# Finer hand-offs at the two ends of a hand-synchronised attention and gated-FFN kernel: first input load by channel halves, last block's layer norms, transposes, down projection and stores by tile or pair

A Trainium2 kernel in raw Bass, reviewed for correctness before it was run.

## The reference

~~~python
import numpy as np
import jax
import jax.numpy as jnp
def _softmax(x, axis=-1):
    return jax.nn.softmax(x, axis=axis)
def _gelu(x):
    return jax.nn.gelu(x, approximate=True)
def _silu(x):
    return jax.nn.silu(x)
def _sigmoid(x):
    return jax.nn.sigmoid(x)
def _layernorm(x, axis=-1, eps=1e-05):
    m = jnp.mean(x, axis=axis, keepdims=True)
    v = jnp.var(x, axis=axis, keepdims=True)
    return (x - m) / jnp.sqrt(v + eps)
def _scatter_add(tgt, idx, src, axis=0):
    return tgt.at[idx].add(src)
def _segment_sum(src, seg, n):
    return jax.ops.segment_sum(src, seg, n)
kernel_name = 'mk_seq_postln_d1_jaxref_r4_d13f98'
def setup_inputs(seed: int=0):
    np.random.seed(seed)
    _w = jnp.asarray
    def _L0_attn_setup():
        import jax, jax.numpy as jnp
        import numpy as np
        NUM_HEADS = 32
        EPS = 1e-15
        key = jax.random.key(seed)
        k1, k2, k3, k4 = jax.random.split(key, 4)
        B, N, C = (8, 1024, 256)
        x = jax.random.normal(k1, (B, N, C), dtype=jnp.float32)
        qkv_weight = jax.random.normal(k2, (3 * C, C), dtype=jnp.float32) * C ** (-0.5)
        proj_weight = jax.random.normal(k3, (C, C), dtype=jnp.float32) * C ** (-0.5)
        proj_bias = jax.random.normal(k4, (C,), dtype=jnp.float32) * 0.01
        return {'x': x, 'qkv_weight': qkv_weight, 'proj_weight': proj_weight, 'proj_bias': proj_bias}
    _L0_attn_in = _L0_attn_setup()
    def _L0_ffn_setup():
        import jax, jax.numpy as jnp
        import numpy as np
        DIM = 256
        HIDDEN = 768
        SCALE = 1.0 / 127.0
        def _dequant(w_int, dtype):
            return w_int.astype(dtype) * jnp.asarray(SCALE, dtype)
        key = jax.random.key(seed)
        k_x, k_g, k_u, k_d = jax.random.split(key, 4)
        x = jax.random.normal(k_x, (4, 512, DIM), dtype=jnp.float32)
        w_gate = jax.random.randint(k_g, (HIDDEN, DIM), -127, 128, dtype=jnp.int32)
        w_up = jax.random.randint(k_u, (HIDDEN, DIM), -127, 128, dtype=jnp.int32)
        w_down = jax.random.randint(k_d, (DIM, HIDDEN), -127, 128, dtype=jnp.int32)
        return {'x': x, 'w_gate': w_gate, 'w_up': w_up, 'w_down': w_down}
    _L0_ffn_in = _L0_ffn_setup()
    _d = {'L0_attn_x': _L0_attn_in['x'], 'L0_attn_qkv_weight': _L0_attn_in['qkv_weight'], 'L0_attn_proj_weight': _L0_attn_in['proj_weight'], 'L0_attn_proj_bias': _L0_attn_in['proj_bias'], 'L0_ffn_w_gate': _L0_ffn_in['w_gate'], 'L0_ffn_w_up': _L0_ffn_in['w_up'], 'L0_ffn_w_down': _L0_ffn_in['w_down']}
    _x0 = _d['L0_attn_x']
    _d['L0_attn_x'] = jax.random.normal(jax.random.fold_in(jax.random.key(seed), 1), (16, 512, 256), dtype=_x0.dtype)
    del _x0
    return _d
def reference(L0_attn_x, L0_attn_qkv_weight, L0_attn_proj_weight, L0_attn_proj_bias, L0_ffn_w_gate, L0_ffn_w_up, L0_ffn_w_down):
    def _L0_attn_ref(x, qkv_weight, proj_weight, proj_bias):
        import jax, jax.numpy as jnp
        import numpy as np
        NUM_HEADS = 32
        EPS = 1e-15
        B, N, C = x.shape
        H = NUM_HEADS
        D = C // H
        qkv = jax.nn.relu(jnp.einsum('bnc,oc->bno', x, qkv_weight))
        qkv = qkv.reshape(B, N, 3, H, D)
        q, k, v = (qkv[:, :, 0], qkv[:, :, 1], qkv[:, :, 2])
        v_pad = jnp.concatenate([v, jnp.ones((B, N, H, 1), dtype=v.dtype)], axis=-1)
        vk = jnp.einsum('bnhe,bnhd->bhed', v_pad.astype(jnp.float32), k.astype(jnp.float32))
        vk_q = jnp.einsum('bhed,bnhd->bnhe', vk, q.astype(jnp.float32))
        proj_input = (vk_q[..., :D] / (vk_q[..., D:] + EPS)).astype(qkv.dtype)
        proj_input = proj_input.reshape(B, N, C)
        y = jnp.einsum('bnc,oc->bno', proj_input, proj_weight) + proj_bias
        return y
    def _L0_ffn_ref(x, w_gate, w_up, w_down):
        import jax, jax.numpy as jnp
        import numpy as np
        DIM = 256
        HIDDEN = 768
        SCALE = 1.0 / 127.0
        def _dequant(w_int, dtype):
            return w_int.astype(dtype) * jnp.asarray(SCALE, dtype)
        wg = _dequant(w_gate, x.dtype)
        wu = _dequant(w_up, x.dtype)
        wd = _dequant(w_down, x.dtype)
        gate = jnp.einsum('bsd,hd->bsh', x, wg)
        up = jnp.einsum('bsd,hd->bsh', x, wu)
        h = jax.nn.silu(gate) * up
        return jnp.einsum('bsh,dh->bsd', h, wd)
    x = L0_attn_x
    x = _layernorm(x + _L0_attn_ref(x, L0_attn_qkv_weight, L0_attn_proj_weight, L0_attn_proj_bias), axis=-1)
    x = _layernorm(x + _L0_ffn_ref(x, L0_ffn_w_gate, L0_ffn_w_up, L0_ffn_w_down), axis=-1)
    return x
_drawn_inputs = setup_inputs
def setup_inputs(seed=0):
    import zlib
    import numpy as np
    out = dict(_drawn_inputs(seed))
    spreads = {}
    factors = {'L0_attn_proj_bias': 4.639}
    for name, (base, spread) in spreads.items():
        noise = np.random.default_rng([zlib.crc32(name.encode()), seed]).standard_normal(out[name].shape)
        drawn = base * np.exp(spread * noise) if base else spread * noise
        out[name] = jnp.asarray(drawn.astype(out[name].dtype))
    for name, factor in factors.items():
        out[name] = (out[name] * factor).astype(out[name].dtype)
    return out
~~~

## The kernel before

This version passed the check below.

~~~python
from contextlib import ExitStack
import numpy as np
import concourse.bass as bass
from concourse import mybir
FP32 = mybir.dt.float32
FP32R = mybir.dt.float32r
INT32 = mybir.dt.int32
ALU = mybir.AluOpType
ACT = mybir.ActivationFunctionType
AX = mybir.AxisListType
P = 128
NB, TB = 16, 512
C = 256
HEADS, HD = 32, 8
HID = 768
KC = C // P
HH = HEADS // KC
NT = TB // P
NH = HID // P
BANK = 512
VW = P + 2
NW = P + HH
DEN_EPS = 1e-15
LN_EPS = 1e-5
WSCALE = float(np.float32(1.0 / 127.0))
class Stage:
    def __init__(self, sem, step=1):
        self.sem, self.step = sem, step
    def done(self, instruction):
        return instruction.then_inc(self.sem, self.step)
    def wait(self, engine, b):
        if not isinstance(b, int) or b >= 0:
            engine.wait_ge(self.sem, (b + 1) * self.step)
def build(nc, x, xT, q_w, kv_w, proj_w, bias, gate_w, up_w, down_w, shape_consts, out):
    ctx = ExitStack()
    with ctx:
        def sb(name, shape, dt=FP32):
            return ctx.enter_context(nc.sbuf_tensor(name, shape, dt))
        def stage(name, step=1):
            return Stage(ctx.enter_context(nc.semaphore(name)), step)
        def stages(name, n):
            return [stage(f"{name}{k}") for k in range(n)]
        consts = sb("consts", [P, 2 * P + HH])
        ident = consts[:, 0:P]
        hblock = consts[:, P:2 * P]
        hcol = consts[:, 2 * P:]
        bias_sb = sb("bias_sb", [P, C])
        ones_col = sb("ones_col", [P, 1])
        wq_raw, wkv_raw = sb("wq_raw", [P, KC, C]), sb("wkv_raw", [P, KC, 2 * C])
        wp_raw = sb("wp_raw", [P, KC, C])
        wg_raw = sb("wg_raw", [P, KC, HID], INT32)
        wu_raw = sb("wu_raw", [P, KC, HID], INT32)
        wd_raw = sb("wd_raw", [P, NH, C], INT32)
        wq_hi, wq_lo = sb("wq_hi", [P, KC, C], FP32R), sb("wq_lo", [P, KC, C], FP32R)
        wkv_hi, wkv_lo = sb("wkv_hi", [P, KC, 2 * C], FP32R), sb("wkv_lo", [P, KC, 2 * C], FP32R)
        wp_hi, wp_lo = sb("wp_hi", [P, KC, C], FP32R), sb("wp_lo", [P, KC, C], FP32R)
        wg_hi, wg_lo = sb("wg_hi", [P, KC, HID], FP32R), sb("wg_lo", [P, KC, HID], FP32R)
        wu_hi, wu_lo = sb("wu_hi", [P, KC, HID], FP32R), sb("wu_lo", [P, KC, HID], FP32R)
        wd_hi, wd_lo = sb("wd_hi", [P, NH, C], FP32R), sb("wd_lo", [P, NH, C], FP32R)
        lo_squares = sb("lo_squares", [P, 3])
        lo_flag = sb("lo_flag", [1, 1])
        xT_raw = sb("xT_raw", [P, KC, TB])
        xT_hi, xT_lo = sb("xT_hi", [P, KC, TB], FP32R), sb("xT_lo", [P, KC, TB], FP32R)
        x_raw = sb("x_raw", [P, NT * C])
        xb = sb("xb", [P, NT * C])
        qT, qT_first = sb("qT", [P, KC, TB]), sb("qT_first", [P, KC, TB])
        kv = sb("kv", [P, NT, 2 * KC, VW])
        vk = sb("vk", [P, KC, NW])
        den = sb("den", [P, NT, HEADS])
        rden = sb("rden", [P, NT, HEADS])
        att = sb("att", [P, NT, C])
        attT_hi, attT_lo = sb("attT_hi", [P, KC, TB], FP32R), sb("attT_lo", [P, KC, TB], FP32R)
        r1 = sb("r1", [P, NT, C])
        st1, mv1 = sb("st1", [P, NT, 6]), sb("mv1", [P, NT, 2])
        ve1, rstd1 = sb("ve1", [P, NT]), sb("rstd1", [P, NT])
        x1, x1_last = sb("x1", [P, NT, C]), sb("x1_last", [P, NT, C])
        x1T_hi, x1T_lo = sb("x1T_hi", [P, KC, TB], FP32R), sb("x1T_lo", [P, KC, TB], FP32R)
        silu = sb("silu", [P, 2, TB])
        h = sb("h", [P, NH, TB])
        lo_junk = h[:].rearrange("p j t -> p (j t)")[:, 0:KC * HID]
        h_hi, h_lo = sb("h_hi", [P, NH, TB], FP32R), sb("h_lo", [P, NH, TB], FP32R)
        r2 = sb("r2", [P, NT, C])
        st2, mv2 = sb("st2", [P, NT, 6]), sb("mv2", [P, NT, 2])
        ve2, rstd2 = sb("ve2", [P, NT]), sb("rstd2", [P, NT])
        out_sb, out_last = sb("out_sb", [P, NT, C]), sb("out_last", [P, NT, C])
        minus_half, ln_eps = sb("minus_half", [P, NT]), sb("ln_eps", [P, NT])
        gate_ps = [ctx.enter_context(nc.psum_tensor(f"gate_ps{n}", [P, BANK], FP32)) for n in range(2)]
        up_ps = [ctx.enter_context(nc.psum_tensor(f"up_ps{n}", [P, BANK], FP32)) for n in range(2)]
        abcd = ctx.enter_context(nc.psum_tensor("abcd_ps", [P, 4, BANK], FP32))
        A, B, CC, D = (abcd[:, n, :] for n in range(4))
        num_ps = abcd[:, :, 0:KC * NW].rearrange("p t (k n) -> p t k n", k=KC)
        wq_in, wkv_in, wp_in, wg_in, wu_in, wd_in = (stage(f"{n}_in", 16) for n in ("wq", "wkv", "wp", "wg", "wu", "wd"))
        consts_in, bias_in = stage("consts_in", 16), stage("bias_in", 16)
        wq_hi_ok, wq_lo_ok, wkv_hi_ok, wkv_lo_ok = (stage(f"{n}_ok") for n in ("wq_hi", "wq_lo", "wkv_hi", "wkv_lo"))
        w_hi_ok, wp_lo_ok, ffn_lo_ok = stage("w_hi_ok"), stage("wp_lo_ok"), stages("ffn_lo_ok", 3)
        squares_ok, flag_mm, flag_ok = stages("squares_ok", 3), stage("flag_mm"), stage("flag_ok")
        ones_ok, pool_consts_ok = stage("ones_ok"), stage("pool_consts_ok")
        xT_in, x_in, stored = stage("xT_in", 16), stage("x_in", 16), stage("stored", 16)
        xT_hi_ok, xT_lo_ok, xb_ok = stage("xT_hi_ok"), stage("xT_lo_ok"), stage("xb_ok")
        q_mm, q_ok = stages("q_mm", KC), stages("q_ok", KC)
        kv_mm, kv_ok = stages("kv_mm", NT), stages("kv_ok", NT)
        vk_mm, ksum_ok, vk_ok = stage("vk_mm"), stage("ksum_ok"), stage("vk_ok")
        num_mm, den_ok, rden_ok, att_ok = stage("num_mm"), stage("den_ok"), stage("rden_ok"), stage("att_ok")
        attT_mm, attT_hi_ok, attT_lo_ok = stages("attT_mm", KC), stages("attT_hi_ok", KC), stages("attT_lo_ok", KC)
        proj_mm, r1_ok = stages("proj_mm", 2), stages("r1_ok", 2)
        st1_ok, mv1_ok, ve1_ok, rstd1_ok, x1_ok = (stage(f"{n}_ok") for n in ("st1", "mv1", "ve1", "rstd1", "x1"))
        x1T_mm, x1T_hi_ok, x1T_lo_ok = stages("x1T_mm", KC), stages("x1T_hi_ok", KC), stages("x1T_lo_ok", KC)
        gate_mm, up_mm = stages("gate_mm", NH), stages("up_mm", NH)
        silu_ok, h_ok = stages("silu_ok", NH), stages("h_ok", NH)
        h_hi_ok, h_lo_ok = stages("h_hi_ok", NH), stages("h_lo_ok", NH)
        down_mm, r2_ok = stages("down_mm", 2), stages("r2_ok", 2)
        st2_ok, mv2_ok, ve2_ok, rstd2_ok, out_ok = (stage(f"{n}_ok") for n in ("st2", "mv2", "ve2", "rstd2", "out"))
        st2_pair, mv2_pair, ve2_pair = stages("st2_pair", 2), stages("mv2_pair", 2), stages("ve2_pair", 2)
        rstd2_pair, out_pair = stages("rstd2_pair", 2), stages("out_pair", 2)
        def f32(tile):
            return tile.bitcast(FP32)
        block = ctx.enter_context(nc.Block())
        @block.sync
        def _(sp):
            def load_xT(b):
                xT_lo_ok.wait(sp, b - 1)
                xT_in.done(sp.dma_start(xT_raw[:], xT[b]))
            def step(n):
                any_n = not isinstance(n, int)
                if any_n or n + 1 < NB:
                    load_xT(n + 1)
                if any_n or n >= 2:
                    out_ok.wait(sp, n - 2)
                    stored.done(sp.dma_start(out[n - 2], out_sb[:].rearrange("p t c -> p (t c)")))
                    stored.wait(sp, n - 2)
                if any_n or n < NB:
                    xb_ok.wait(sp, n - 1)
                    x_in.done(sp.dma_start(x_raw[:], x[n]))
            load_xT(0)
            wq_in.done(sp.dma_start(wq_raw[:], q_w))
            wkv_in.done(sp.dma_start(wkv_raw[:], kv_w))
            consts_in.done(sp.dma_start(consts[:], shape_consts))
            x_in.done(sp.dma_start(x_raw[:], x[0]))
            bias_in.done(sp.dma_start(bias_sb[:], bias.partition_broadcast(P)))
            wp_in.done(sp.dma_start(wp_raw[:], proj_w))
            load_xT(1)
            wg_in.done(sp.dma_start(wg_raw[:], gate_w))
            wu_in.done(sp.dma_start(wu_raw[:], up_w))
            wd_in.done(sp.dma_start(wd_raw[:], down_w))
            step(1)
            with sp.Fori(2, NB - 1) as n:
                step(n)
            step(NB - 1)
            step(NB)
            for n in range(2):
                out_pair[n].wait(sp, 0)
                halves = slice(n * 2 * C, (n + 1) * 2 * C)
                stored.done(sp.dma_start(out[NB - 1][:, halves],
                                         out_last[:, 2 * n:2 * n + 2, :].rearrange("p t c -> p (t c)")))
            sp.wait_ge(stored.sem, 16 * (NB + 1))
        @block.gpsimd
        def _(pool):
            nc.gpsimd.memset(ln_eps[:], LN_EPS)
            pool_consts_ok.done(nc.gpsimd.memset(minus_half[:], -0.5))
            def rstd(b, mv, mv_ok, ve, ve_ok, rs, rs_ok, tiles=slice(0, NT)):
                mv_ok.wait(pool, b)
                ve_ok.done(nc.gpsimd.tensor_tensor(ve[:, tiles], mv[:, tiles, 1], ln_eps[:, tiles], ALU.add))
                ve_ok.wait(pool, b)
                rs_ok.done(nc.gpsimd.tensor_tensor(rs[:, tiles], ve[:, tiles], minus_half[:, tiles], ALU.pow))
            def rstd_1(b):
                rstd(b, mv1, mv1_ok, ve1, ve1_ok, rstd1, rstd1_ok)
            def rstd_2(b):
                rstd(b, mv2, mv2_ok, ve2, ve2_ok, rstd2, rstd2_ok)
            def xT_lo_of(b):
                xT_hi_ok.wait(pool, b)
                xT_lo_ok.done(nc.gpsimd.tensor_tensor(xT_lo[:], xT_raw[:], f32(xT_hi[:]), ALU.subtract))
            def xb_of(b):
                x_in.wait(pool, b)
                r1_ok[1].wait(pool, b - 1)
                xb_ok.done(nc.gpsimd.tensor_tensor(
                    xb[:].rearrange("p (t c) -> p t c", t=NT), x_raw[:].rearrange("p (t c) -> p t c", t=NT),
                    bias_sb[:].unsqueeze(1).to_broadcast([P, NT, C]), ALU.add))
            wq_hi_ok.wait(pool, 0)
            wq_lo_ok.done(nc.gpsimd.tensor_tensor(wq_lo[:], wq_raw[:], f32(wq_hi[:]), ALU.subtract))
            pool_consts_ok.wait(pool, 0)
            bias_in.wait(pool, 0)
            xb_of(0)
            rstd_1(0)
            with pool.Fori(1, NB - 1) as i:
                xT_lo_of(i + 1)
                xb_of(i)
                rstd_1(i)
                rstd_2(i - 1)
            xb_of(NB - 1)
            rstd_1(NB - 1)
            rstd_2(NB - 2)
            for n in range(2):
                rstd(0, mv2, mv2_pair[n], ve2, ve2_pair[n], rstd2, rstd2_pair[n], slice(2 * n, 2 * n + 2))
        @block.scalar
        def _(act):
            def relu(dst, src, ok):
                ok.done(nc.scalar.activation(dst, src, ACT.Relu))
            def rounded(dst, src, ok):
                ok.done(nc.scalar.activation(dst, src, ACT.Copy))
            def silu_of(b, *blocks):
                for j in blocks:
                    gate_mm[j].wait(act, b)
                    silu_ok[j].done(nc.scalar.activation(silu[:, j % 2, :], gate_ps[j % 2][:], ACT.Silu, scale=WSCALE))
            def h_hi_of(b, *blocks):
                for j in blocks:
                    h_ok[j].wait(act, b)
                    rounded(h_hi[:, j, :], h[:, j, :], h_hi_ok[j])
            def xT_hi_of(b):
                xT_in.wait(act, b)
                kv_mm[NT - 1].wait(act, b - 1)
                rounded(xT_hi[:], xT_raw[:], xT_hi_ok)
            def q_relu(b, banks=(CC, D), dst=qT):
                for k in range(KC):
                    q_mm[k].wait(act, b)
                    relu(dst[:, k, :], banks[k], q_ok[k])
            def kv_relu(t, b, bank):
                kv_mm[t].wait(act, b)
                relu(kv[:, t, :, 0:P], bank.rearrange("p (n c) -> p n c", c=P), kv_ok[t])
            def T_hi_of(b, T_mm, T_hi, T_hi_ok, banks):
                for k in range(KC):
                    T_mm[k].wait(act, b)
                    rounded(T_hi[:, k, :], banks[k], T_hi_ok[k])
            def attT_hi_of(b):
                T_hi_of(b, attT_mm, attT_hi, attT_hi_ok, (A, B))
            def x1T_hi_of(b, banks=(CC, D)):
                T_hi_of(b, x1T_mm, x1T_hi, x1T_hi_ok, banks)
            nc.scalar.preload_act_table(ACT.Silu)
            wq_in.wait(act, 0)
            rounded(wq_hi[:], wq_raw[:], wq_hi_ok)
            wkv_in.wait(act, 0)
            rounded(wkv_hi[:], wkv_raw[:], wkv_hi_ok)
            q_relu(0, dst=qT_first)
            for t in range(NT):
                kv_relu(t, 0, (A, B)[t % 2])
            xT_hi_of(1)
            q_relu(1, (gate_ps[0][:], gate_ps[1][:]))
            kv_relu(0, 1, up_ps[0][:])
            kv_relu(1, 1, up_ps[1][:])
            attT_hi_of(0)
            kv_relu(2, 1, gate_ps[0][:])
            kv_relu(3, 1, gate_ps[1][:])
            for n, lo in enumerate((wg_lo, wu_lo, wd_lo)):
                ffn_lo_ok[n].wait(act, 0)
                if n:
                    squares_ok[n - 1].wait(act, 0)
                squares_ok[n].done(nc.scalar.activation(
                    lo_junk, f32(lo[:]).rearrange("p a b -> p (a b)"), ACT.Square, accum_out=lo_squares[:, n:n + 1]))
            x1T_hi_of(0, (gate_ps[1][:], up_ps[1][:]))
            def step(i, qkv=True):
                silu_of(i - 1, 0)
                if qkv:
                    xT_hi_of(i + 1)
                h_hi_of(i - 1, 0)
                silu_of(i - 1, 1)
                h_hi_of(i - 1, 1)
                silu_of(i - 1, 2, 3)
                h_hi_of(i - 1, 2, 3)
                attT_hi_of(i)
                silu_of(i - 1, 4, 5)
                h_hi_of(i - 1, 4, 5)
                if qkv:
                    q_relu(i + 1)
                    kv_relu(0, i + 1, A)
                    kv_relu(1, i + 1, B)
                x1T_hi_of(i)
                if qkv:
                    kv_relu(2, i + 1, A)
                    kv_relu(3, i + 1, B)
            with act.Fori(1, NB - 1) as i:
                step(i)
            step(NB - 1, qkv=False)
            silu_of(NB - 1, 0)
            for j in range(NH):
                if j + 1 < NH:
                    silu_of(NB - 1, j + 1)
                h_hi_of(NB - 1, j)
        @block.vector
        def _(dve):
            def rounded(hi, raw, ok, n=0):
                ok.done(nc.vector.tensor_copy(hi, raw))
                ok.wait(dve, n)
            def minus_hi(lo, raw, hi):
                return nc.vector.tensor_tensor(lo, raw, f32(hi), ALU.subtract)
            def h_of(b, *blocks):
                for j in blocks:
                    silu_ok[j].wait(dve, b)
                    up_mm[j].wait(dve, b)
                    h_ok[j].done(nc.vector.scalar_tensor_tensor(
                        out=h[:, j, :], in0=up_ps[j % 2][:], scalar=WSCALE, in1=silu[:, j % 2, :],
                        op0=ALU.mult, op1=ALU.mult))
            def h_lo_of(b, *blocks):
                for j in blocks:
                    h_hi_ok[j].wait(dve, b)
                    h_lo_ok[j].done(minus_hi(h_lo[:, j, :], h[:, j, :], h_hi[:, j, :]))
            def xT_lo_of(b):
                xT_hi_ok.wait(dve, b)
                xT_lo_ok.done(minus_hi(xT_lo[:], xT_raw[:], xT_hi[:]))
            def vk_of(b):
                vk_mm.wait(dve, b)
                vkv = A[:, 0:KC * VW].rearrange("p (k n) -> p k n", k=KC)
                nc.vector.tensor_tensor(vk[:, :, 0:P], vkv[:, :, 0:P],
                                        hblock.unsqueeze(1).to_broadcast([P, KC, P]), ALU.mult)
                vk_ok.done(nc.vector.tensor_tensor(vk[:, :, P:NW], vkv[:, :, P:P + 1].to_broadcast([P, KC, HH]),
                                                   hcol.unsqueeze(1).to_broadcast([P, KC, HH]), ALU.mult))
            def att_of(b):
                num_mm.wait(dve, b)
                den_ok.done(nc.vector.tensor_scalar(
                    den[:].rearrange("p t (k n) -> p t k n", k=KC), num_ps[:, :, :, P:NW], DEN_EPS, None, ALU.add))
                den_ok.wait(dve, b)
                rden_ok.done(nc.vector.reciprocal(rden[:], den[:]))
                rden_ok.wait(dve, b)
                for t in range(NT):
                    last = nc.vector.tensor_tensor(
                        att[:, t, :].rearrange("p (k n e) -> p k n e", k=KC, e=HD),
                        num_ps[:, t, :, 0:P].rearrange("p k (n e) -> p k n e", e=HD),
                        rden[:, t, :].rearrange("p (k n) -> p k n", k=KC).unsqueeze(3).to_broadcast([P, KC, HH, HD]),
                        ALU.mult)
                att_ok.done(last)
            def T_lo_of(b, T_hi_ok, T_lo_ok, T_hi, T_lo, banks):
                for k in range(KC):
                    T_hi_ok[k].wait(dve, b)
                    T_lo_ok[k].done(minus_hi(T_lo[:, k, :], banks[k], T_hi[:, k, :]))
            def attT_lo_of(b):
                T_lo_of(b, attT_hi_ok, attT_lo_ok, attT_hi, attT_lo, (A, B))
            def x1T_lo_of(b, banks=(CC, D)):
                T_lo_of(b, x1T_hi_ok, x1T_lo_ok, x1T_hi, x1T_lo, banks)
            def pair(tile, n):
                return tile[:, 2 * n:2 * n + 2, :].rearrange("p t c -> p (t c)")
            def stats(st, r, n, ok=None):
                for t in (2 * n, 2 * n + 1):
                    last = nc.vector.bn_stats(st[:, t, :], r[:, t, :])
                if ok:
                    ok.done(last)
            def aggregated(st, mv, ok, tiles=range(NT)):
                for t in tiles:
                    last = nc.vector.bn_aggr(mv[:, t, :], st[:, t, :])
                ok.done(last)
            def r1_of(b):
                xb_ok.wait(dve, b)
                for n in range(2):
                    proj_mm[n].wait(dve, b)
                    r1_ok[n].done(nc.vector.tensor_tensor(pair(r1, n), (CC, D)[n],
                                                          xb[:, n * 2 * C:(n + 1) * 2 * C], ALU.add))
                    r1_ok[n].wait(dve, b)
                    stats(st1, r1, n, st1_ok if n else None)
            def r2_add(b, n, x1_of_b):
                down_mm[n].wait(dve, b)
                r2_ok[n].done(nc.vector.scalar_tensor_tensor(
                    out=pair(r2, n), in0=(A, B)[n], scalar=WSCALE, in1=pair(x1_of_b, n), op0=ALU.mult, op1=ALU.add))
            def normed(dst, r, mv, rs, ok, tiles=range(NT)):
                for t in tiles:
                    last = nc.vector.tensor_scalar(dst[:, t, :], r[:, t, :], mv[:, t, 0:1], rs[:, t:t + 1],
                                                   ALU.subtract, ALU.mult)
                ok.done(last)
            def x1_of(b, dst):
                rstd1_ok.wait(dve, b)
                normed(dst, r1, mv1, rstd1, x1_ok)
            def out_of(b):
                rstd2_ok.wait(dve, b)
                normed(out_sb, r2, mv2, rstd2, out_ok)
            xT_in.wait(dve, 0)
            xT_hi_ok.done(nc.vector.tensor_copy(xT_hi[:], xT_raw[:]))
            xT_lo_of(0)
            wkv_hi_ok.wait(dve, 0)
            wkv_lo_ok.done(minus_hi(wkv_lo[:], wkv_raw[:], wkv_hi[:]))
            nc.vector.memset(kv[:, :, :, P:VW], 1.0)
            ones_ok.done(nc.vector.memset(ones_col[:], 1.0))
            wp_in.wait(dve, 0)
            rounded(wp_hi[:], wp_raw[:], w_hi_ok, 0)
            wp_lo_ok.done(minus_hi(wp_lo[:], wp_raw[:], wp_hi[:]))
            wg_in.wait(dve, 0)
            rounded(wg_hi[:], wg_raw[:], w_hi_ok, 1)
            ffn_lo_ok[0].done(minus_hi(wg_lo[:], wg_raw[:], wg_hi[:]))
            xT_lo_of(1)
            consts_in.wait(dve, 0)
            vk_of(0)
            wu_in.wait(dve, 0)
            rounded(wu_hi[:], wu_raw[:], w_hi_ok, 2)
            ffn_lo_ok[1].done(minus_hi(wu_lo[:], wu_raw[:], wu_hi[:]))
            att_of(0)
            attT_lo_of(0)
            wd_in.wait(dve, 0)
            rounded(wd_hi[:], wd_raw[:], w_hi_ok, 3)
            ffn_lo_ok[2].done(minus_hi(wd_lo[:], wd_raw[:], wd_hi[:]))
            r1_of(0)
            st1_ok.wait(dve, 0)
            aggregated(st1, mv1, mv1_ok)
            vk_of(1)
            x1_of(0, x1)
            flag_mm.wait(dve, 0)
            flag_ok.done(nc.vector.reduce_sum(lo_flag[:], up_ps[0][0:1, 0:3], AX.X))
            x1T_lo_of(0, (gate_ps[1][:], up_ps[1][:]))
            def second_part(i):
                h_of(i - 1, 2, 3)
                h_lo_of(i - 1, 2, 3)
                attT_lo_of(i)
                h_of(i - 1, 4, 5)
                h_lo_of(i - 1, 4, 5)
                r1_of(i)
                st1_ok.wait(dve, i)
                r2_add(i - 1, 0, x1)
                aggregated(st1, mv1, mv1_ok)
                r2_ok[0].wait(dve, i - 1)
                stats(st2, r2, 0)
                r2_add(i - 1, 1, x1)
                r2_ok[1].wait(dve, i - 1)
                stats(st2, r2, 1, st2_ok)
                st2_ok.wait(dve, i - 1)
                x1_of(i, x1)
                aggregated(st2, mv2, mv2_ok)
                out_of(i - 1)
                x1T_lo_of(i)
            att_of(1)
            for j in range(2):
                h_of(0, j)
                h_lo_of(0, j)
            second_part(1)
            with dve.Fori(2, NB - 1) as i:
                h_of(i - 1, 0)
                h_lo_of(i - 1, 0)
                vk_of(i)
                h_of(i - 1, 1)
                h_lo_of(i - 1, 1)
                att_of(i)
                second_part(i)
            i = NB - 1
            h_of(i - 1, 0)
            h_lo_of(i - 1, 0)
            vk_of(i)
            h_of(i - 1, 1)
            h_lo_of(i - 1, 1)
            att_of(i)
            h_of(i - 1, 2, 3)
            h_lo_of(i - 1, 2, 3)
            attT_lo_of(i)
            h_of(i - 1, 4, 5)
            h_lo_of(i - 1, 4, 5)
            r1_of(i)
            st1_ok.wait(dve, i)
            aggregated(st1, mv1, mv1_ok)
            x1_of(i, x1_last)
            r2_add(i - 1, 0, x1)
            x1T_lo_of(i)
            r2_ok[0].wait(dve, i - 1)
            stats(st2, r2, 0)
            r2_add(i - 1, 1, x1)
            r2_ok[1].wait(dve, i - 1)
            stats(st2, r2, 1, st2_ok)
            st2_ok.wait(dve, i - 1)
            aggregated(st2, mv2, mv2_ok)
            i = NB
            h_of(i - 1, 0, 1)
            stored.wait(dve, i - 3)
            out_of(i - 2)
            for j in range(NH):
                if j >= 1 and j + 1 < NH:
                    h_of(i - 1, j + 1)
                h_lo_of(i - 1, j)
            for n in range(2):
                tiles = range(2 * n, 2 * n + 2)
                r2_add(i - 1, n, x1_last)
                r2_ok[n].wait(dve, i - 1)
                stats(st2, r2, n, st2_pair[n])
                st2_pair[n].wait(dve, 0)
                aggregated(st2, mv2, mv2_pair[n], tiles)
            for n in range(2):
                rstd2_pair[n].wait(dve, 0)
                normed(out_last, r2, mv2, rstd2, out_pair[n], range(2 * n, 2 * n + 2))
        @block.tensor
        def _(pe):
            mm = nc.tensor.matmul
            flag = pe.alloc_register("ffn_weights_need_lo")
            def add_up(dst, pairs, start=True, stop=True):
                for n, (lhsT, rhs) in enumerate(pairs):
                    last = mm(dst, lhsT, rhs, start=start and n == 0, stop=stop and n == len(pairs) - 1)
                return last
            def q_of(b, banks=(CC, D), free=None):
                for k in range(KC):
                    o = slice(k * P, (k + 1) * P)
                    if free:
                        free[k].wait(pe, b - 1)
                    add_up(banks[k], [(wq_hi[:, c, o], xt[:, c, :]) for c in range(KC) for xt in (xT_hi, xT_lo)],
                           stop=False)
                    if isinstance(b, int) and b == 0 and k == 0:
                        wq_lo_ok.wait(pe, 0)
                    q_mm[k].done(add_up(banks[k], [(wq_lo[:, c, o], xT_hi[:, c, :]) for c in range(KC)], start=False))
            def kv_of(t, b, bank):
                tok = slice(t * P, (t + 1) * P)
                kv_mm[t].done(add_up(bank, [p for c in range(KC) for p in (
                    (xT_lo[:, c, tok], wkv_hi[:, c, :]),
                    (xT_hi[:, c, tok], wkv_hi[:, c, :]),
                    (xT_hi[:, c, tok], wkv_lo[:, c, :]))]))
            def vk_of(b):
                kv_ok[NT - 1].wait(pe, b)
                for k in range(KC):
                    vk_mm_last = add_up(A[:, k * VW:(k + 1) * VW],
                                        [(kv[:, t, k, 0:P], kv[:, t, KC + k, :]) for t in range(NT)])
                vk_mm.done(vk_mm_last)
            def num_of(b, q=qT):
                vk_ok.wait(pe, b)
                q_ok[KC - 1].wait(pe, b)
                for t in range(NT):
                    for k in range(KC):
                        last = mm(abcd[:, t, k * NW:(k + 1) * NW], q[:, k, t * P:(t + 1) * P], vk[:, k, :],
                                  start=True, stop=True)
                num_mm.done(last)
            def transposed(src, banks, mms):
                for k in range(KC):
                    for t in range(NT):
                        last = nc.tensor.transpose(banks[k][:, t * P:(t + 1) * P], src[:, t, k * P:(k + 1) * P], ident)
                    mms[k].done(last)
            def attT_of(b):
                att_ok.wait(pe, b)
                transposed(att, (A, B), attT_mm)
            def x1T_of(b, src, banks=(CC, D)):
                x1_ok.wait(pe, b)
                transposed(src, banks, x1T_mm)
            def proj_of(b):
                attT_lo_ok[KC - 1].wait(pe, b)
                for t in range(NT):
                    tok = slice(t * P, (t + 1) * P)
                    last = add_up((CC, D)[t // 2][:, (t % 2) * C:(t % 2 + 1) * C], [p for c in range(KC) for p in (
                        (attT_lo[:, c, tok], wp_hi[:, c, :]),
                        (attT_hi[:, c, tok], wp_hi[:, c, :]),
                        (attT_hi[:, c, tok], wp_lo[:, c, :]))])
                    if t % 2:
                        proj_mm[t // 2].done(last)
            def gate_up(b, *blocks):
                for j in blocks:
                    if j == 0:
                        x1T_lo_ok[KC - 1].wait(pe, b)
                    if j >= 2:
                        h_ok[j - 2].wait(pe, b)
                    o = slice(j * P, (j + 1) * P)
                    gate_hi, up_hi, gate_lo, up_lo = (
                        [(w[:, c, o], x1T[:, c, :]) for c in range(KC) for x1T in (x1T_hi, x1T_lo)]
                        for w in (wg_hi, wu_hi, wg_lo, wu_lo))
                    gate, up = gate_ps[j % 2][:], up_ps[j % 2][:]
                    add_up(gate, gate_hi[:-1], stop=False)
                    add_up(up, up_hi[:-1], stop=False)
                    with pe.If_ne(flag, 0):
                        add_up(gate, gate_lo, start=False, stop=False)
                        add_up(up, up_lo, start=False, stop=False)
                    gate_mm[j].done(add_up(gate, gate_hi[-1:], start=False))
                    up_mm[j].done(add_up(up, up_hi[-1:], start=False))
            def down_of(b, tiles=range(NT)):
                for t in tiles:
                    tok = slice(t * P, (t + 1) * P)
                    dst = (A, B)[t // 2][:, (t % 2) * C:(t % 2 + 1) * C]
                    for j in range(NH):
                        if t == 0:
                            h_lo_ok[j].wait(pe, b)
                        if j == NH - 1:
                            with pe.If_ne(flag, 0):
                                add_up(dst, [(part[:, jj, tok], wd_lo[:, jj, :]) for jj in range(NH)
                                             for part in (h_hi, h_lo)], start=False, stop=False)
                        last = add_up(dst, [(h_hi[:, j, tok], wd_hi[:, j, :]), (h_lo[:, j, tok], wd_hi[:, j, :])],
                                      start=j == 0, stop=j == NH - 1)
                    if t % 2:
                        down_mm[t // 2].done(last)
            def last_part(i):
                down_of(i - 1)
                xT_lo_ok.wait(pe, i + 1)
                q_of(i + 1, free=r1_ok)
                for t in range(2):
                    r2_ok[t].wait(pe, i - 1)
                    kv_of(t, i + 1, (A, B)[t])
                q_ok[KC - 1].wait(pe, i + 1)
                x1T_of(i, x1)
                for t in range(2, NT):
                    kv_ok[t - 2].wait(pe, i + 1)
                    kv_of(t, i + 1, (A, B)[t % 2])
            def first_part(i):
                gate_up(i - 1, 0)
                vk_of(i)
                gate_up(i - 1, 1)
                num_of(i)
            def middle_part(i):
                gate_up(i - 1, 2, 3)
                attT_of(i)
                gate_up(i - 1, 4, 5)
                proj_of(i)
            wq_hi_ok.wait(pe, 0)
            xT_lo_ok.wait(pe, 0)
            q_of(0)
            wkv_lo_ok.wait(pe, 0)
            for t in range(NT):
                kv_ok[t % 2].wait(pe, 0 if t >= 2 else -1)
                kv_of(t, 0, (A, B)[t % 2])
            ones_ok.wait(pe, 0)
            vk_of(0)
            xT_lo_ok.wait(pe, 1)
            q_of(1, (gate_ps[0][:], gate_ps[1][:]))
            num_of(0, qT_first)
            kv_of(0, 1, up_ps[0][:])
            kv_of(1, 1, up_ps[1][:])
            consts_in.wait(pe, 0)
            attT_of(0)
            for t in range(2, NT):
                q_ok[t - 2].wait(pe, 1)
                kv_of(t, 1, gate_ps[t - 2][:])
            wp_lo_ok.wait(pe, 0)
            proj_of(0)
            vk_of(1)
            r1_ok[1].wait(pe, 0)
            num_of(1)
            squares_ok[2].wait(pe, 0)
            flag_mm.done(mm(up_ps[0][0:1, 0:3], ones_col[:], lo_squares[:], start=True, stop=True))
            x1T_of(0, x1, (gate_ps[1][:], up_ps[1][:]))
            flag_ok.wait(pe, 0)
            pe.reg_load(flag, lo_flag[:].bitcast(INT32))
            gate_up(0, 0, 1)
            middle_part(1)
            last_part(1)
            with pe.Fori(2, NB - 1) as i:
                first_part(i)
                middle_part(i)
                last_part(i)
            i = NB - 1
            first_part(i)
            middle_part(i)
            down_of(i - 1, range(0, NT - 1))
            x1T_of(i, x1_last)
            down_of(i - 1, range(NT - 1, NT))
            gate_up(i, *range(NH))
            r2_ok[1].wait(pe, i - 1)
            down_of(i)
def kernel(L0_attn_x, L0_attn_qkv_weight, L0_attn_proj_weight, L0_attn_proj_bias,
           L0_ffn_w_gate, L0_ffn_w_up, L0_ffn_w_down):
    import concourse.bacc as bacc
    from concourse.bass_utils import run_bass_kernel_spmd
    def blocks(w):
        w = np.asarray(w)
        return np.ascontiguousarray(w.T.reshape(w.shape[1] // P, P, w.shape[0]).transpose(1, 0, 2))
    x = np.ascontiguousarray(np.asarray(L0_attn_x))
    head = np.arange(P) // HD
    arrays = {
        "x_tok": x.reshape(NB, P, NT * C),
        "x_chan": np.ascontiguousarray(x.reshape(NB, P, NT, KC, P).transpose(0, 4, 3, 2, 1)).reshape(NB, P, KC, TB),
        "w_q": blocks(np.asarray(L0_attn_qkv_weight)[:C]),
        "w_kv": blocks(np.asarray(L0_attn_qkv_weight)[C:]),
        "w_proj": blocks(L0_attn_proj_weight),
        "b_proj": np.asarray(L0_attn_proj_bias),
        "w_gate": blocks(L0_ffn_w_gate),
        "w_up": blocks(L0_ffn_w_up),
        "w_down": blocks(L0_ffn_w_down),
        "shape_consts": np.concatenate([np.eye(P), head[:, None] == head[None, :], head[:, None] == np.arange(HH)],
                                       axis=1).astype(np.float32),
    }
    nc = bacc.Bacc("TRN2", target_bir_lowering=False, num_devices=1)
    args = [nc.dram_tensor(n, a.shape, mybir.dt.from_np(a.dtype), kind="ExternalInput").ap() for n, a in arrays.items()]
    out = nc.dram_tensor("out", (NB, P, NT * C), FP32, kind="ExternalOutput").ap()
    build(nc, *args, out)
    result = run_bass_kernel_spmd(nc, [arrays], core_ids=[0])
    return result.results[0]["out"].reshape(x.shape)
~~~

## The change

The change shortens the pipeline's ramp-up and drain. The first block's transposed input is loaded, rounded and split one channel half at a time, so the first query matmuls can start once half the data has landed. In the last block, the first layer norm and its transposes proceed by pairs of token tiles. The last down projection gives each token tile its own PSUM bank, so residual add, statistics, normalisation and store run tile by tile behind the matmuls.

~~~diff
--- before.py
+++ after.py
@@ -109,10 +109,17 @@
         silu_ok, h_ok = stages("silu_ok", NH), stages("h_ok", NH)
         h_hi_ok, h_lo_ok = stages("h_hi_ok", NH), stages("h_lo_ok", NH)
         down_mm, r2_ok = stages("down_mm", 2), stages("r2_ok", 2)
         st2_ok, mv2_ok, ve2_ok, rstd2_ok, out_ok = (stage(f"{n}_ok") for n in ("st2", "mv2", "ve2", "rstd2", "out"))
-        st2_pair, mv2_pair, ve2_pair = stages("st2_pair", 2), stages("mv2_pair", 2), stages("ve2_pair", 2)
-        rstd2_pair, out_pair = stages("rstd2_pair", 2), stages("out_pair", 2)
+        xT_half_in, xT_hi_half, xT_lo_half = ([stage(f"{n}_half"), n_ok] for n, n_ok in (
+            ("xT_in", xT_in), ("xT_hi", xT_hi_ok), ("xT_lo", xT_lo_ok)))
+        xT_half_in[0].step = xT_in.step
+        st1_pair, mv1_pair, ve1_pair = stages("st1_pair", 2), stages("mv1_pair", 2), stages("ve1_pair", 2)
+        rstd1_pair, x1_pair = stages("rstd1_pair", 2), stages("x1_pair", 2)
+        down_tile, r2_tile, st2_tile = stages("down_tile", NT), stages("r2_tile", NT), stages("st2_tile", NT)
+        mv2_tile, ve2_tile = stages("mv2_tile", NT), stages("ve2_tile", NT)
+        rstd2_tile, out_tile = stages("rstd2_tile", NT), stages("out_tile", NT)
+        last_down = [bank[:, :C] for bank in (A, B, CC, D)]
         def f32(tile):
             return tile.bitcast(FP32)
         block = ctx.enter_context(nc.Block())
         @block.sync
@@ -130,10 +137,11 @@
                     stored.wait(sp, n - 2)
                 if any_n or n < NB:
                     xb_ok.wait(sp, n - 1)
                     x_in.done(sp.dma_start(x_raw[:], x[n]))
-            load_xT(0)
+            xT_half_in[0].done(sp.dma_start(xT_raw[:, 0, :], xT[0][:, 0, :]))
             wq_in.done(sp.dma_start(wq_raw[:], q_w))
+            xT_half_in[1].done(sp.dma_start(xT_raw[:, 1, :], xT[0][:, 1, :]))
             wkv_in.done(sp.dma_start(wkv_raw[:], kv_w))
             consts_in.done(sp.dma_start(consts[:], shape_consts))
             x_in.done(sp.dma_start(x_raw[:], x[0]))
             bias_in.done(sp.dma_start(bias_sb[:], bias.partition_broadcast(P)))
@@ -146,14 +154,12 @@
             with sp.Fori(2, NB - 1) as n:
                 step(n)
             step(NB - 1)
             step(NB)
-            for n in range(2):
-                out_pair[n].wait(sp, 0)
-                halves = slice(n * 2 * C, (n + 1) * 2 * C)
-                stored.done(sp.dma_start(out[NB - 1][:, halves],
-                                         out_last[:, 2 * n:2 * n + 2, :].rearrange("p t c -> p (t c)")))
-            sp.wait_ge(stored.sem, 16 * (NB + 1))
+            for t in range(NT):
+                out_tile[t].wait(sp, 0)
+                stored.done(sp.dma_start(out[NB - 1][:, t * C:(t + 1) * C], out_last[:, t, :]))
+            sp.wait_ge(stored.sem, 16 * (NB - 1 + NT))
         @block.gpsimd
         def _(pool):
             nc.gpsimd.memset(ln_eps[:], LN_EPS)
             pool_consts_ok.done(nc.gpsimd.memset(minus_half[:], -0.5))
@@ -186,12 +192,13 @@
                 xb_of(i)
                 rstd_1(i)
                 rstd_2(i - 1)
             xb_of(NB - 1)
-            rstd_1(NB - 1)
+            for n in range(2):
+                rstd(0, mv1, mv1_pair[n], ve1, ve1_pair[n], rstd1, rstd1_pair[n], slice(2 * n, 2 * n + 2))
             rstd_2(NB - 2)
-            for n in range(2):
-                rstd(0, mv2, mv2_pair[n], ve2, ve2_pair[n], rstd2, rstd2_pair[n], slice(2 * n, 2 * n + 2))
+            for t in range(NT):
+                rstd(0, mv2, mv2_tile[t], ve2, ve2_tile[t], rstd2, rstd2_tile[t], slice(t, t + 1))
         @block.scalar
         def _(act):
             def relu(dst, src, ok):
                 ok.done(nc.scalar.activation(dst, src, ACT.Relu))
@@ -334,16 +341,21 @@
             def aggregated(st, mv, ok, tiles=range(NT)):
                 for t in tiles:
                     last = nc.vector.bn_aggr(mv[:, t, :], st[:, t, :])
                 ok.done(last)
-            def r1_of(b):
+            def r1_of(b, pairs=False):
                 xb_ok.wait(dve, b)
                 for n in range(2):
                     proj_mm[n].wait(dve, b)
                     r1_ok[n].done(nc.vector.tensor_tensor(pair(r1, n), (CC, D)[n],
                                                           xb[:, n * 2 * C:(n + 1) * 2 * C], ALU.add))
                     r1_ok[n].wait(dve, b)
-                    stats(st1, r1, n, st1_ok if n else None)
+                    if pairs:
+                        stats(st1, r1, n, st1_pair[n])
+                        st1_pair[n].wait(dve, 0)
+                        aggregated(st1, mv1, mv1_pair[n], range(2 * n, 2 * n + 2))
+                    else:
+                        stats(st1, r1, n, st1_ok if n else None)
             def r2_add(b, n, x1_of_b):
                 down_mm[n].wait(dve, b)
                 r2_ok[n].done(nc.vector.scalar_tensor_tensor(
                     out=pair(r2, n), in0=(A, B)[n], scalar=WSCALE, in1=pair(x1_of_b, n), op0=ALU.mult, op1=ALU.add))
@@ -357,11 +369,13 @@
                 normed(dst, r1, mv1, rstd1, x1_ok)
             def out_of(b):
                 rstd2_ok.wait(dve, b)
                 normed(out_sb, r2, mv2, rstd2, out_ok)
-            xT_in.wait(dve, 0)
-            xT_hi_ok.done(nc.vector.tensor_copy(xT_hi[:], xT_raw[:]))
-            xT_lo_of(0)
+            for c in range(KC):
+                xT_half_in[c].wait(dve, 0)
+                xT_hi_half[c].done(nc.vector.tensor_copy(xT_hi[:, c, :], xT_raw[:, c, :]))
+                xT_hi_half[c].wait(dve, 0)
+                xT_lo_half[c].done(minus_hi(xT_lo[:, c, :], xT_raw[:, c, :], xT_hi[:, c, :]))
             wkv_hi_ok.wait(dve, 0)
             wkv_lo_ok.done(minus_hi(wkv_lo[:], wkv_raw[:], wkv_hi[:]))
             nc.vector.memset(kv[:, :, :, P:VW], 1.0)
             ones_ok.done(nc.vector.memset(ones_col[:], 1.0))
@@ -434,12 +448,12 @@
             h_lo_of(i - 1, 2, 3)
             attT_lo_of(i)
             h_of(i - 1, 4, 5)
             h_lo_of(i - 1, 4, 5)
-            r1_of(i)
-            st1_ok.wait(dve, i)
-            aggregated(st1, mv1, mv1_ok)
-            x1_of(i, x1_last)
+            r1_of(i, pairs=True)
+            for n in range(2):
+                rstd1_pair[n].wait(dve, 0)
+                normed(x1_last, r1, mv1, rstd1, x1_pair[n], range(2 * n, 2 * n + 2))
             r2_add(i - 1, 0, x1)
             x1T_lo_of(i)
             r2_ok[0].wait(dve, i - 1)
             stats(st2, r2, 0)
@@ -455,18 +469,22 @@
             for j in range(NH):
                 if j >= 1 and j + 1 < NH:
                     h_of(i - 1, j + 1)
                 h_lo_of(i - 1, j)
-            for n in range(2):
-                tiles = range(2 * n, 2 * n + 2)
-                r2_add(i - 1, n, x1_last)
-                r2_ok[n].wait(dve, i - 1)
-                stats(st2, r2, n, st2_pair[n])
-                st2_pair[n].wait(dve, 0)
-                aggregated(st2, mv2, mv2_pair[n], tiles)
-            for n in range(2):
-                rstd2_pair[n].wait(dve, 0)
-                normed(out_last, r2, mv2, rstd2, out_pair[n], range(2 * n, 2 * n + 2))
+            for t in range(NT):
+                down_tile[t].wait(dve, 0)
+                r2_tile[t].done(nc.vector.scalar_tensor_tensor(
+                    out=r2[:, t, :], in0=last_down[t], scalar=WSCALE,
+                    in1=x1_last[:, t, :], op0=ALU.mult, op1=ALU.add))
+                r2_tile[t].wait(dve, 0)
+                st2_tile[t].done(nc.vector.bn_stats(st2[:, t, :], r2[:, t, :]))
+                st2_tile[t].wait(dve, 0)
+                aggregated(st2, mv2, mv2_tile[t], (t,))
+                if t:
+                    rstd2_tile[t - 1].wait(dve, 0)
+                    normed(out_last, r2, mv2, rstd2, out_tile[t - 1], (t - 1,))
+            rstd2_tile[t].wait(dve, 0)
+            normed(out_last, r2, mv2, rstd2, out_tile[t], (t,))
         @block.tensor
         def _(pe):
             mm = nc.tensor.matmul
             flag = pe.alloc_register("ffn_weights_need_lo")
@@ -478,10 +496,13 @@
                 for k in range(KC):
                     o = slice(k * P, (k + 1) * P)
                     if free:
                         free[k].wait(pe, b - 1)
-                    add_up(banks[k], [(wq_hi[:, c, o], xt[:, c, :]) for c in range(KC) for xt in (xT_hi, xT_lo)],
-                           stop=False)
+                    for c in range(KC):
+                        if isinstance(b, int) and b == 0:
+                            xT_lo_half[c].wait(pe, 0)
+                        add_up(banks[k], [(wq_hi[:, c, o], xt[:, c, :]) for xt in (xT_hi, xT_lo)],
+                               start=c == 0, stop=False)
                     if isinstance(b, int) and b == 0 and k == 0:
                         wq_lo_ok.wait(pe, 0)
                     q_mm[k].done(add_up(banks[k], [(wq_lo[:, c, o], xT_hi[:, c, :]) for c in range(KC)], start=False))
             def kv_of(t, b, bank):
@@ -542,21 +563,23 @@
                         add_up(gate, gate_lo, start=False, stop=False)
                         add_up(up, up_lo, start=False, stop=False)
                     gate_mm[j].done(add_up(gate, gate_hi[-1:], start=False))
                     up_mm[j].done(add_up(up, up_hi[-1:], start=False))
+            def down_part(b, t, blocks, dst):
+                tok = slice(t * P, (t + 1) * P)
+                for j in blocks:
+                    if t == 0:
+                        h_lo_ok[j].wait(pe, b)
+                    if j == NH - 1:
+                        with pe.If_ne(flag, 0):
+                            add_up(dst, [(part[:, jj, tok], wd_lo[:, jj, :]) for jj in range(NH)
+                                         for part in (h_hi, h_lo)], start=False, stop=False)
+                    last = add_up(dst, [(h_hi[:, j, tok], wd_hi[:, j, :]), (h_lo[:, j, tok], wd_hi[:, j, :])],
+                                  start=j == 0, stop=j == NH - 1)
+                return last
             def down_of(b, tiles=range(NT)):
                 for t in tiles:
-                    tok = slice(t * P, (t + 1) * P)
-                    dst = (A, B)[t // 2][:, (t % 2) * C:(t % 2 + 1) * C]
-                    for j in range(NH):
-                        if t == 0:
-                            h_lo_ok[j].wait(pe, b)
-                        if j == NH - 1:
-                            with pe.If_ne(flag, 0):
-                                add_up(dst, [(part[:, jj, tok], wd_lo[:, jj, :]) for jj in range(NH)
-                                             for part in (h_hi, h_lo)], start=False, stop=False)
-                        last = add_up(dst, [(h_hi[:, j, tok], wd_hi[:, j, :]), (h_lo[:, j, tok], wd_hi[:, j, :])],
-                                      start=j == 0, stop=j == NH - 1)
+                    last = down_part(b, t, range(NH), (A, B)[t // 2][:, (t % 2) * C:(t % 2 + 1) * C])
                     if t % 2:
                         down_mm[t // 2].done(last)
             def last_part(i):
                 down_of(i - 1)
@@ -580,9 +603,8 @@
                 attT_of(i)
                 gate_up(i - 1, 4, 5)
                 proj_of(i)
             wq_hi_ok.wait(pe, 0)
-            xT_lo_ok.wait(pe, 0)
             q_of(0)
             wkv_lo_ok.wait(pe, 0)
             for t in range(NT):
                 kv_ok[t % 2].wait(pe, 0 if t >= 2 else -1)
@@ -619,13 +641,25 @@
             i = NB - 1
             first_part(i)
             middle_part(i)
             down_of(i - 1, range(0, NT - 1))
-            x1T_of(i, x1_last)
+            for n in range(2):
+                x1_pair[n].wait(pe, 0)
+                for k in range(KC):
+                    for t in (2 * n, 2 * n + 1):
+                        last = nc.tensor.transpose((CC, D)[k][:, t * P:(t + 1) * P],
+                                                   x1_last[:, t, k * P:(k + 1) * P], ident)
+                    if n:
+                        x1T_mm[k].done(last)
             down_of(i - 1, range(NT - 1, NT))
             gate_up(i, *range(NH))
             r2_ok[1].wait(pe, i - 1)
-            down_of(i)
+            for t in range(2):
+                down_part(i, t, range(NH - 1), last_down[t])
+            for t in range(2):
+                down_tile[t].done(down_part(i, t, range(NH - 1, NH), last_down[t]))
+            for t in range(2, NT):
+                down_tile[t].done(down_part(i, t, range(NH), last_down[t]))
 def kernel(L0_attn_x, L0_attn_qkv_weight, L0_attn_proj_weight, L0_attn_proj_bias,
            L0_ffn_w_gate, L0_ffn_w_up, L0_ffn_w_down):
     import concourse.bacc as bacc
     from concourse.bass_utils import run_bass_kernel_spmd
~~~

## The check

The check is the build for the chip, then a run in the instruction-level simulator with its race detector on. The run must end, and the outputs must be finite and agree with the reference within bounds. The ways it can end:

A. it passes
B. a data race: two accesses to the same memory (SBUF, PSUM or DRAM) that nothing orders, a PSUM bank conflict among them
C. a semaphore race: a wait that different increments can meet, or an increment or clear that is not ordered with a wait and can change what the wait sees
D. deadlock or hang: instructions wait on each other for ever, whether the build finds the cycle, the simulator stops, or the run times out
E. NaN or inf turns up in an output or on the way
F. wrong values: finite, but they differ from the reference by more than the check allows
G. a read of memory that was never written or still holds another tile's data, or an access out of bounds
H. the build refuses the kernel: no space, an operand or instruction that the hardware rules do not allow, or a check of the builder such as low-precision accumulation
I. the chip stops the program with an error

## The review, before the run

**First input halves.**
- `xT_half_in[0]` is a new semaphore with its step set to 16. `xT_half_in[1]` is `xT_in` itself, so `xT_in` still reads 16 after block 0 and 32 after `load_xT(1)`.
- The same aliasing leaves `xT_hi_ok` and `xT_lo_ok` at 1 after block 0. ACT's `xT_hi_of(1)`, DVE's `xT_lo_of(1)` and Pool's later trips therefore see their old counts.
- `load_xT(1)` overwrites `xT_raw` after `xT_lo_ok` >= 1. That increment sits on DVE's last read of half 1, and the half 0 reads precede it in DVE order.
- PE lost its wait before `q_of(0)` but has `xT_lo_half[c].wait(pe, 0)` before each half's matmuls. DVE signals lo only after waiting on hi, so both operands are covered.
- `xT_lo_ok` cannot reach 2 early. That needs ACT's `xT_hi_of(1)`, which waits for `kv_mm[NT - 1]`.
- `start=c == 0` combined with `n == 0` gives one start per bank, and the matmul order is unchanged.

**First layer norm of block 15.**
- `st1_pair`, `mv1_pair`, `ve1_pair` and `rstd1_pair` each get one increment and are waited on at 1.
- Pool runs `xb_of(15)`, the two pairs, then `rstd_2(14)`. DVE asks in the same order, so there is no cycle.
- Nobody still waits for the sixteenth `st1_ok`, `mv1_ok`, `rstd1_ok` or `x1_ok`.
- Pool's write of `rstd1` follows `mv1_pair`, which follows DVE's earlier `x1_of(14)` reads.
- Pair slices of `mv1` and `rstd1` touch disjoint words.

**Transposes into CC and D (doubtful place).**
- Pair 0 writes columns 0:256 of both banks while pair 1 is still being normalised.
- DVE must already have finished reading D for `r1`. It has: `r1_of(i, pairs=True)` completes both adds before the `normed` loop, so `x1_pair[0]` covers both reads.
- `x1T_mm[k].done(last)` fires only for `n == 1`, once per k. ACT then reads CC while PE writes only D, as before.

**Last down projection (least trusted).**
- `last_down` uses columns 0:256 of A, B, CC and D. Two groups are open together, in A and B, which are different banks. Neither start clears the other's written-bits.
- The second call uses `range(NH - 1, NH)`, so `start=j == 0` is false and `stop` is true.
- `h_lo_ok[0..4]` are waited on in the first t=0 call and `h_lo_ok[5]` in the second. This comes before the `If_ne` body, which reads every block.
- A and B are free: `r2_ok[1].wait(pe, i - 1)` needs 15 increments, and blocks 0 to 14 give 15. The A read is earlier on DVE.
- CC and D are free: `gate_up(15)` waited on `x1T_lo_ok[KC - 1]`, which follows ACT's reads too.
- DVE reads bank t only after `down_tile[t]`, and PE never returns to that bank. No collision was found.

**Final norm and stores.**
- `r2`, `st2` and `mv2` dependencies each have their own wait. `normed` reads `mv2` after `rstd2_tile`, which chains through Pool's wait on `mv2_tile`.
- `out_of(14)` has finished with `rstd2` before `mv2_tile[0]` lets Pool overwrite it.
- `x1_last` reaches the residual add through PE, ACT and `x1T_lo_of`, so its same-engine read is ordered.
- After the loop `t` is 3, so the last tile is normalised and signalled.
- Stores total 15 + 4 = 19. The final wait is `16 * (NB - 1 + NT)` = 304 = 19 * 16. Per-tile slices cover all 1024 columns.

**Resources and numerics.**
- PSUM is still 8 banks, and no SBUF tile was added.
- Semaphores rise from 125 to 156. The Trainium skill's overview gives 256 per core; how many the builder keeps back is not shown, a small residual risk.
- Shapes such as `mv[:, t:t+1, 1]` against `ve[:, t:t+1]` are both [P, 1].
- Products and accumulation order match the passing version, so the values should too.

Chances: A 90%, B 3%, C 1%, D 1%, E 0.5%, F 1%, G 0.5%, H 2.5%, I 0.5%.

Forecast: A

## The result

The version passed the check.

## An earlier try

An earlier version of this change failed with a data race:

~~~text
PsumBankConflict: PSUM bank conflict (core 0): DVE READ(abcd_ps) and the earlier PE WRITE(abcd_ps) both use PSUM bank 4, partitions 0-31, and nothing orders them: the earlier instruction is PE instruction #2997 and engine DVE is only synchronized with PE instructions through #2983. Two engines may not access one 2048-byte PSUM bank within the same 32-partition quadrant at the same time, reads included and whether or not their bytes overlap (here partitions 0-127 on PE and 0-127 on DVE): the bank is one single-ported RAM per partition and the hardware does not arbitrate. On trn2 the NEFF runs to completion and NRT reports TRAINIUM_NC_ERROR_TYPE_PSUM_COLLISION (NRT_EXEC_COMPLETED_WITH_ERR, code 1004), a colliding read can return corrupted data and a colliding Activation or DVE write is mostly dropped; measured for every pairing of a PE write, an Activation read or write and a DVE read or write in one block, clean across quadrants and across banks. Order the two with a semaphore wait, or put them on different banks. (neuron-cc's scheduler fences such pairs, in a pass concourse does not run; Tile serializes the accesses to each PSUM bank.)
[cut]
~~~

From that version to this one:

~~~diff
--- before.py
+++ after.py
@@ -118,7 +118,7 @@
         down_tile, r2_tile, st2_tile = stages("down_tile", NT), stages("r2_tile", NT), stages("st2_tile", NT)
         mv2_tile, ve2_tile = stages("mv2_tile", NT), stages("ve2_tile", NT)
         rstd2_tile, out_tile = stages("rstd2_tile", NT), stages("out_tile", NT)
-        last_tiles = (0, 2, 1, 3)
+        last_down = [bank[:, :C] for bank in (A, B, CC, D)]
         def f32(tile):
             return tile.bitcast(FP32)
         block = ctx.enter_context(nc.Block())
@@ -155,7 +155,7 @@
                 step(n)
             step(NB - 1)
             step(NB)
-            for t in last_tiles:
+            for t in range(NT):
                 out_tile[t].wait(sp, 0)
                 stored.done(sp.dma_start(out[NB - 1][:, t * C:(t + 1) * C], out_last[:, t, :]))
             sp.wait_ge(stored.sem, 16 * (NB - 1 + NT))
@@ -196,7 +196,7 @@
             for n in range(2):
                 rstd(0, mv1, mv1_pair[n], ve1, ve1_pair[n], rstd1, rstd1_pair[n], slice(2 * n, 2 * n + 2))
             rstd_2(NB - 2)
-            for t in last_tiles:
+            for t in range(NT):
                 rstd(0, mv2, mv2_tile[t], ve2, ve2_tile[t], rstd2, rstd2_tile[t], slice(t, t + 1))
         @block.scalar
         def _(act):
@@ -470,19 +470,18 @@
                 if j >= 1 and j + 1 < NH:
                     h_of(i - 1, j + 1)
                 h_lo_of(i - 1, j)
-            for n, t in enumerate(last_tiles):
+            for t in range(NT):
                 down_tile[t].wait(dve, 0)
                 r2_tile[t].done(nc.vector.scalar_tensor_tensor(
-                    out=r2[:, t, :], in0=(A, B)[t // 2][:, (t % 2) * C:(t % 2 + 1) * C], scalar=WSCALE,
+                    out=r2[:, t, :], in0=last_down[t], scalar=WSCALE,
                     in1=x1_last[:, t, :], op0=ALU.mult, op1=ALU.add))
                 r2_tile[t].wait(dve, 0)
                 st2_tile[t].done(nc.vector.bn_stats(st2[:, t, :], r2[:, t, :]))
                 st2_tile[t].wait(dve, 0)
                 aggregated(st2, mv2, mv2_tile[t], (t,))
-                if n:
-                    before = last_tiles[n - 1]
-                    rstd2_tile[before].wait(dve, 0)
-                    normed(out_last, r2, mv2, rstd2, out_tile[before], (before,))
+                if t:
+                    rstd2_tile[t - 1].wait(dve, 0)
+                    normed(out_last, r2, mv2, rstd2, out_tile[t - 1], (t - 1,))
             rstd2_tile[t].wait(dve, 0)
             normed(out_last, r2, mv2, rstd2, out_tile[t], (t,))
         @block.tensor
@@ -565,9 +564,8 @@
                         add_up(up, up_lo, start=False, stop=False)
                     gate_mm[j].done(add_up(gate, gate_hi[-1:], start=False))
                     up_mm[j].done(add_up(up, up_hi[-1:], start=False))
-            def down_part(b, t, blocks):
+            def down_part(b, t, blocks, dst):
                 tok = slice(t * P, (t + 1) * P)
-                dst = (A, B)[t // 2][:, (t % 2) * C:(t % 2 + 1) * C]
                 for j in blocks:
                     if t == 0:
                         h_lo_ok[j].wait(pe, b)
@@ -580,7 +578,7 @@
                 return last
             def down_of(b, tiles=range(NT)):
                 for t in tiles:
-                    last = down_part(b, t, range(NH))
+                    last = down_part(b, t, range(NH), (A, B)[t // 2][:, (t % 2) * C:(t % 2 + 1) * C])
                     if t % 2:
                         down_mm[t // 2].done(last)
             def last_part(i):
@@ -655,12 +653,12 @@
             down_of(i - 1, range(NT - 1, NT))
             gate_up(i, *range(NH))
             r2_ok[1].wait(pe, i - 1)
-            for t in last_tiles[:2]:
-                down_part(i, t, range(NH - 1))
-            for t in last_tiles[:2]:
-                down_tile[t].done(down_part(i, t, range(NH - 1, NH)))
-            for t in last_tiles[2:]:
-                down_tile[t].done(down_part(i, t, range(NH)))
+            for t in range(2):
+                down_part(i, t, range(NH - 1), last_down[t])
+            for t in range(2):
+                down_tile[t].done(down_part(i, t, range(NH - 1, NH), last_down[t]))
+            for t in range(2, NT):
+                down_tile[t].done(down_part(i, t, range(NH), last_down[t]))
 def kernel(L0_attn_x, L0_attn_qkv_weight, L0_attn_proj_weight, L0_attn_proj_bias,
            L0_ffn_w_gate, L0_ffn_w_up, L0_ffn_w_down):
     import concourse.bacc as bacc
~~~

## Why

**Down projection of the last block: one bank per token tile.** `last_down = [bank[:, :C] for bank in (A, B, CC, D)]` gives each tile a bank. DVE waits on `down_tile[t]` before reading `last_down[t]`. PE raises `down_tile[t]` on the tile's last matmul and never writes that bank again. PE may therefore run on into the next tile while DVE reads.

The earlier try decides this point. It kept two tiles per bank, `(A, B)[t // 2][:, (t % 2) * C:(t % 2 + 1) * C]`, in the order `last_tiles = (0, 2, 1, 3)`. PE finished tile 0 in A, then tile 2 in B, then began tile 1 in A. `down_tile[0]` ordered DVE's add for tile 0 behind tile 0's matmuls, and nothing ordered it with tile 1's. The columns were disjoint, but the bank was the same.

The report names "PSUM bank 4, partitions 0-31". If banks follow allocation order, the two gate and two up banks are 0 to 3, so bank 4 is A. In that layout only tile 0's add and tile 1's matmuls can meet there unordered: no PE write to A follows tile 1. Moving the tiles to four banks, with the tile order now 0 to 3, is what separates that version from the passing one.

**Two groups open at once.** Tiles 0 and 1 stop after five hidden blocks and finish later. They sit in A and B, so neither start clears the other's written-bits. Running this order with both tiles in A would break it: by the Trainium skill's PSUM page, tile 1's start clears the whole bank's bits, and tile 0's last block would then overwrite its sum (not run).

**A and B free again.** `r2_ok[1].wait(pe, i - 1)` with i = 15 asks for 15. The adds of blocks 0 to 14 give 15, and DVE reads A before B.

**CC and D free again.** `gate_up(i, *range(NH))` waits on `x1T_lo_ok[KC - 1]` at j = 0. That follows DVE's reads of both banks, and each of those follows ACT's read.

**Transposes by pair.** Pair 0 writes columns of both CC and D. `x1_pair[0]` is raised only after `r1_of(i, pairs=True)` has done both residual adds. Normalising pair 0 inside that loop would let PE write D before DVE had read it (not run). In this block `x1T_mm[k]` fires only under `if n:`, after the bank's last transpose.

**First load by halves.** The second entries of `xT_half_in`, `xT_hi_half` and `xT_lo_half` are the old semaphores, so they still stand at 16, 1 and 1 after block 0. The first half has its own semaphores, and `xT_half_in[0].step = xT_in.step` makes its step 16. PE's removed `xT_lo_ok.wait(pe, 0)` is replaced by `xT_lo_half[c].wait(pe, 0)` before each half's matmuls.

**Stores.** Four stores share `stored`, but nothing waits on a value between them. The last wait is 16 * (15 + 4) = 304, the full count.

**Not settled.** No output error or timing is printed, so the pass shows agreement within bounds and no speed-up. The pass does not test the `If_ne(flag, 0)` bodies: the printed FFN weights are integers from -127 to 127, so their low parts and `flag` are zero and the bodies did not run. The cut report does not name the tile; that comes from the layout.

## On a chip

The pass does not show the time saved, and it does not show that ScalarE's Silu on silicon matches the simulator's: the Trainium skill's ScalarE page describes that engine's functions as fitted tables with per-function error budgets. The low-weight branches under `flag` have not been exercised either: the printed integer weights leave the low parts zero.

## The review in hindsight

The forecast was right. The deciding step was "DVE reads bank t only after `down_tile[t]`, and PE never returns to that bank." The earlier try failed for lack of exactly that property, and the review had also marked the last down projection as least trusted. Its counts hold: 15 increments of `r2_ok[1]`, 304 for `stored`, 156 semaphores.

One line is thinner than it should be. "CC and D are free" cites `x1T_lo_ok[KC - 1]` and leaves the reader to see that it covers CC as well as D. It does, because DVE reads CC first in `T_lo_of`, each time after ACT's rounding of that bank.

## What to carry to other kernels

When a consumer's wait is made finer, from a pair of tiles to one tile, list the banks that the producer writes next. If any later tile lies in the same PSUM bank and quadrant and nothing makes the producer wait for the consumer's read, the finer wait leaves a conflict even though the columns are disjoint. Separate banks, the coarser wait, or a producer wait on the read are the options to consider; recheck every later write to the bank after choosing one. When accumulation groups are split so that two are open at once, check that they are in different banks. When an existing semaphore is reused for part of a split transfer, recount it at every later wait.
